# Row-tiled per-patch weight selection in interleaved bursts, with the paired-convolution fix-up moved to ScalarE and the middle-tap fills moved to GpSimd

A Trainium2 kernel in raw Bass, reviewed for correctness before it was run.

## The reference

~~~python
import numpy as np
import jax
import jax.numpy as jnp
def _softmax(x, axis=-1):
    return jax.nn.softmax(x, axis=axis)
def _gelu(x):
    return jax.nn.gelu(x, approximate=True)
def _silu(x):
    return jax.nn.silu(x)
def _sigmoid(x):
    return jax.nn.sigmoid(x)
def _layernorm(x, axis=-1, eps=1e-05):
    m = jnp.mean(x, axis=axis, keepdims=True)
    v = jnp.var(x, axis=axis, keepdims=True)
    return (x - m) / jnp.sqrt(v + eps)
def _scatter_add(tgt, idx, src, axis=0):
    return tgt.at[idx].add(src)
def _segment_sum(src, seg, n):
    return jax.ops.segment_sum(src, seg, n)
kernel_name = 'mk_conv_preact_d1_conv_nchw64_r2_faa51e'
def setup_inputs(seed: int=0):
    np.random.seed(seed)
    _w = jnp.asarray
    def _rec_inputs():
        import jax
        import jax.numpy as jnp
        _gk = jax.random.key(seed)
        x = 7.22e-05 + 1 * jax.random.normal(jax.random.fold_in(_gk, 1), (32, 32, 32, 32), jnp.float32)
        return x
    x = _rec_inputs()
    def _L0_conv_setup():
        import jax, jax.numpy as jnp
        import numpy as np
        PS = 8
        E = 8
        def patchify(x, ps):
            B, C, h, w = x.shape
            nv, nh = (h // ps, w // ps)
            xp = jnp.pad(x, ((0, 0), (0, 0), (1, 1), (1, 1)))
            k = ps + 2
            iv = jnp.arange(nv)[:, None] * ps + jnp.arange(k)[None, :]
            ih = jnp.arange(nh)[:, None] * ps + jnp.arange(k)[None, :]
            win = xp[:, :, iv[:, None, :, None], ih[None, :, None, :]]
            return win.reshape(B * nv * nh, C, k, k)
        def unpatchify(y, h, w, ps):
            y = y[:, :, 1:-1, 1:-1]
            nv, nh = (h // ps, w // ps)
            C = y.shape[1]
            p = y.reshape(-1, C, nv * nh, ps * ps)
            B = p.shape[0]
            p = p.transpose(0, 1, 3, 2)
            p = p.reshape(B, C, ps, ps, nv, nh)
            p = p.transpose(0, 1, 4, 2, 5, 3)
            return p.reshape(B, C, h, w)
        key = jax.random.key(seed)
        k1, k2, k3 = jax.random.split(key, 3)
        C = 32
        x = jax.random.normal(k1, (32, C, 32, 32), dtype=jnp.float32)
        Wg = jax.random.normal(k2, (C, E), dtype=jnp.float32) * 0.05
        bg = jnp.zeros((E,), dtype=jnp.float32)
        Wexp = jax.random.normal(k3, (E, C, C, 3, 3), dtype=jnp.float32) * 0.05
        bexp = jnp.zeros((E, C), dtype=jnp.float32)
        return {'x': x, 'Wg': Wg, 'bg': bg, 'Wexp': Wexp, 'bexp': bexp}
    _L0_conv_all = _L0_conv_setup()
    _L0_conv_in = {k: v for k, v in _L0_conv_all.items() if k in ('Wg', 'bg', 'Wexp', 'bexp')}
    del _L0_conv_all
    return {'x': x, 'L0_conv_Wg': _L0_conv_in['Wg'], 'L0_conv_bg': _L0_conv_in['bg'], 'L0_conv_Wexp': _L0_conv_in['Wexp'], 'L0_conv_bexp': _L0_conv_in['bexp']}
def reference(x, L0_conv_Wg, L0_conv_bg, L0_conv_Wexp, L0_conv_bexp):
    import jax
    import jax.numpy as jnp
    def _L0_conv_ref(x, Wg, bg, Wexp, bexp):
        import jax, jax.numpy as jnp
        import numpy as np
        PS = 8
        E = 8
        def patchify(x, ps):
            B, C, h, w = x.shape
            nv, nh = (h // ps, w // ps)
            xp = jnp.pad(x, ((0, 0), (0, 0), (1, 1), (1, 1)))
            k = ps + 2
            iv = jnp.arange(nv)[:, None] * ps + jnp.arange(k)[None, :]
            ih = jnp.arange(nh)[:, None] * ps + jnp.arange(k)[None, :]
            win = xp[:, :, iv[:, None, :, None], ih[None, :, None, :]]
            return win.reshape(B * nv * nh, C, k, k)
        def unpatchify(y, h, w, ps):
            y = y[:, :, 1:-1, 1:-1]
            nv, nh = (h // ps, w // ps)
            C = y.shape[1]
            p = y.reshape(-1, C, nv * nh, ps * ps)
            B = p.shape[0]
            p = p.transpose(0, 1, 3, 2)
            p = p.reshape(B, C, ps, ps, nv, nh)
            p = p.transpose(0, 1, 4, 2, 5, 3)
            return p.reshape(B, C, h, w)
        B, C, H, W = x.shape
        v_pad = PS - H % PS
        h_pad = PS - W % PS
        x = jnp.pad(x, ((0, 0), (0, 0), (0, v_pad), (0, h_pad)))
        h, w = (x.shape[2], x.shape[3])
        patched = patchify(x, PS)
        feat = patched.mean(axis=(2, 3))
        logits = feat @ Wg + bg
        probs = jax.nn.softmax(logits, axis=-1)
        routing = jax.nn.one_hot(jnp.argmax(logits, axis=-1), E, dtype=probs.dtype) * probs
        def expert(w_, b_):
            y = jax.lax.conv_general_dilated(patched, w_, (1, 1), 'SAME', dimension_numbers=('NCHW', 'OIHW', 'NCHW'))
            return jax.nn.relu(y + b_[None, :, None, None])
        outs = jax.vmap(expert)(Wexp, bexp)
        combined = jnp.einsum('ne,encij->ncij', routing, outs)
        y = unpatchify(combined, h, w, PS)
        return y[:, :, :H, :W]
    def _gn(v, G=32, eps=1e-05):
        B_, C_, H_, W_ = v.shape
        g = v.reshape(B_, G, C_ // G, H_, W_)
        m = jnp.mean(g, axis=(2, 3, 4), keepdims=True)
        s = jnp.var(g, axis=(2, 3, 4), keepdims=True)
        return ((g - m) / jnp.sqrt(s + eps)).reshape(v.shape)
    def _ln_c(v, eps=1e-06):
        m = jnp.mean(v, axis=1, keepdims=True)
        s = jnp.var(v, axis=1, keepdims=True)
        return (v - m) / jnp.sqrt(s + eps)
    def _ln_t(v, eps=1e-05):
        m = jnp.mean(v, axis=-1, keepdims=True)
        s = jnp.var(v, axis=-1, keepdims=True)
        return (v - m) / jnp.sqrt(s + eps)
    def _to_tokens(v):
        B_, C_, H_, W_ = v.shape
        return v.reshape(B_, C_, H_ * W_).transpose(0, 2, 1)
    def _from_tokens(t, like):
        B_, C_, H_, W_ = like.shape
        return t.transpose(0, 2, 1).reshape(B_, C_, H_, W_)
    x = x + _L0_conv_ref(_gn(x), L0_conv_Wg, L0_conv_bg, L0_conv_Wexp, L0_conv_bexp)
    return x
_drawn_inputs = setup_inputs
def setup_inputs(seed=0):
    import zlib
    import numpy as np
    out = dict(_drawn_inputs(seed))
    spreads = {'L0_conv_bg': (0.0, 0.1), 'L0_conv_bexp': (0.0, 0.8)}
    factors = {}
    for name, (base, spread) in spreads.items():
        noise = np.random.default_rng([zlib.crc32(name.encode()), seed]).standard_normal(out[name].shape)
        drawn = base * np.exp(spread * noise) if base else spread * noise
        out[name] = jnp.asarray(drawn.astype(out[name].dtype))
    for name, factor in factors.items():
        out[name] = (out[name] * factor).astype(out[name].dtype)
    return out
~~~

## The kernel before

This version passed the check below.

~~~python
from contextlib import ExitStack
import concourse.bass as bass
from concourse import mybir
B, C, H, W = 32, 32, 32, 32
E, TAPS, PS = 8, 3, 8
NB = 5
NP = NB * NB
KEEP = H // PS
GI, GROUPS = 4, B // 4
GN = GI * NP
PIX = PS * PS
WIN = PS + 2
PITCH = NB * PS + 2
KROWS = PS * WIN
KC = TAPS * C + 1
KP = KC + 1
KW = 128
NW = TAPS * C
WG = C // 16
PARTS = 3
LOT, LOTS = NB, NP // NB
CH = 5
CHUNKS = [(t, min(CH, NW - t)) for t in range(0, NW, CH)]
NCH = len(CHUNKS)
NCB = 4
XB = 4
SQ = 32
HALF = H * W // 2
C_ID, C_BG, C_CODE, C_OWNED, C_OWN, C_SPAN, C_END = 0, 64, 72, 200, 400, 656, 912
ROUTING_AT = ({11: "logits", 14: "select"}, {1: "logits", 5: "select"})
CHUNKS_AT = ((14, 17, 19, 22, 24), (7, 12, 14, 17, 19))
BURST = NCB
EARLY = 2
PART_LOTS = ((0, EARLY), (EARLY, LOTS))
READS = 2 * GI
PAIRED = (3, 4)
LATE_AT = {4: 2, 6: 3, 8: 4}
WARM_UP = (8, 4)
FULL_ROWS = KEEP * PS + 1
def group_order(g):
    has_next, steady = g + 1 < GROUPS, min(g, 1)
    chunks = [("chunk", c) for c in range(NCH)] if has_next else []
    order = []
    for n in range(NP):
        order.append(("conv", n))
        if n in ROUTING_AT[steady] and has_next:
            order.append((ROUTING_AT[steady][n],))
        if n in CHUNKS_AT[steady]:
            order += chunks[:BURST]
            chunks = chunks[BURST:]
    return order + chunks
def build(nc, x, gates, weights, consts, ones, out):
    fp32, bf16 = mybir.dt.float32, mybir.dt.bfloat16
    ALU, ACT, AX = mybir.AluOpType, mybir.ActivationFunctionType, mybir.AxisListType
    with ExitStack() as ctx:
        def sb(name, shape, dt=fp32):
            return ctx.enter_context(nc.sbuf_tensor(name, shape, dt))
        def bank(name, banks=1):
            return ctx.enter_context(nc.psum_tensor(name, [128, 512 * banks], fp32))
        def sem(name):
            return ctx.enter_context(nc.semaphore(name))
        XG = [sb(f"XG{u}", [128, GN, KROWS]) for u in range(2)]
        WS = [sb(f"WS{u}", [128, 2, NW, GN // 2]) for u in range(2)]
        XT = [sb(f"XT{i}", [128, H * W]) for i in range(XB)]
        XN = sb("XN", [128, PITCH * PITCH])
        WIND = sb("WIND", [128, NP * WIN * WIN])
        YT = sb("YT", [128, 2, NP * C])
        BLK = sb("BLK", [128, H * W])
        WPF = sb("WPF", [128, NW * KP + KW - KP], bf16)
        CONST = sb("CONST", [128, C_END])
        GATE = sb("GATE", [128, 2 * E * NP])
        STATS = sb("STATS", [128, 12])
        MV = sb("MV", [128, 2])
        VAR, LN, ROOT, RSTD, NEWT = (sb(n, [128, 1]) for n in ("VAR", "LN", "ROOT", "RSTD", "NEWT"))
        SUMS = sb("SUMS", [128, NP])
        ROWS = sb("ROWS", [128, PITCH, NB])
        SHARE = sb("SHARE", [128, 2 * E])
        LOGIT, LMINUS, LEXP, LCODE = (sb(n, [128, E]) for n in ("LOGIT", "LMINUS", "LEXP", "LCODE"))
        LMAX, LSUM, LPICK, PROB = (sb(n, [128, 1]) for n in ("LMAX", "LSUM", "LPICK", "PROB"))
        HOT = sb("HOT", [128, 128], bf16)
        HOTT = sb("HOTT", [128, GN], bf16)
        PTWO = sb("PTWO", [128, 2])
        PBM = [sb(f"PBM{i}", [128, KEEP * W]) for i in range(2)]
        def wide(co, kx):
            at = (co * TAPS + kx) * KP
            return WPF[:, at:at + KW]
        IDB = CONST[:].bitcast(bf16)[:, 2 * C_ID:2 * C_ID + 128]
        BG = CONST[0:GN, C_BG:C_BG + E]
        WROW = WG * TAPS * KP
        spare = XG[1][:].rearrange("p n k -> p (n k)")
        W0 = spare[:, 0:WROW]
        WPART = spare[:, 1024:1024 + PARTS * WROW // 2].bitcast(bf16).rearrange("p (t f) -> p t f", t=PARTS)
        conv_bank = [bank(f"conv_bank{i}") for i in range(NCB)]
        chunk_bank = [bank(f"chunk_bank{i}") for i in range(NCB)]
        windows_dram = [nc.dram_tensor(f"windows{u}", (GI * C * NP, WIN * WIN), fp32).ap() for u in range(2)]
        x_loaded = [sem(f"x_loaded{i}") for i in range(XB)]
        w_loaded, const_loaded, gate_loaded = sem("w_loaded"), sem("const_loaded"), sem("gate_loaded")
        half_loaded = [sem(f"half_loaded{h}") for h in range(2)]
        rest_ready, part_ready, wp_loaded = sem("rest_ready"), sem("part_ready"), sem("wp_loaded")
        wind_zeroed, pads_set, wp_zeroed = sem("wind_zeroed"), sem("pads_set"), sem("wp_zeroed")
        ones_set = [sem(f"ones_set{u}") for u in range(2)]
        chain = sem("chain")
        var_ready, ln_done, root_ready = sem("var_ready"), sem("ln_done"), sem("root_ready")
        normalised = sem("normalised")
        strip_ready, windows_written = sem("strip_ready"), sem("windows_written")
        share_ready = sem("share_ready")
        early_filled, late_filled = sem("early_filled"), sem("late_filled")
        part_loaded = [[sem(f"part_loaded{u}_{part}") for part in range(2)] for u in range(2)]
        logits_done = sem("logits_done")
        centred, exp_done = sem("centred"), sem("exp_done")
        onehot_ready, select_done, select_copied = sem("onehot_ready"), sem("select_done"), sem("select_copied")
        prob_ready, prob_done, prob_copied = sem("prob_ready"), sem("prob_done"), sem("prob_copied")
        chunk_done, chunk_copied, chunk_copied_dve = sem("chunk_done"), sem("chunk_copied"), sem("chunk_copied_dve")
        conv_done, lot_turned = sem("conv_done"), sem("lot_turned")
        out_ready, out_stored = sem("out_ready"), sem("out_stored")
        x_rows = x.rearrange("(g b) c h w -> g (b c) (h w)", b=GI)
        out_rows = out.rearrange("(g b) c h w -> g (b c) (h w)", b=GI)
        def middle_tap(u, lot):
            first, middle, third = (XG[u][ky * C:(ky + 1) * C].rearrange("p (b n) k -> p b n k", b=GI)
                                    [:, :, lot * LOT:(lot + 1) * LOT] for ky in range(TAPS))
            return [(middle[:, :, :, 0:KROWS - WIN], first[:, :, :, WIN:KROWS]),
                    (middle[:, :, :, KROWS - WIN:KROWS], third[:, :, :, KROWS - 2 * WIN:KROWS - WIN])]
        def copied(g, c):
            if g > 0:
                return chunk_copied, NCH // 2 + (g - 1) * NCH + c + 1
            return (chunk_copied_dve if c % 2 else chunk_copied), c // 2 + 1
        def x_arrived(g):
            return x_loaded[g % XB], 32 * (g // XB + (g % XB > 0))
        def writes_done(g):
            return 16 * KEEP * (g + 1)
        def weights_of(g, c):
            t, n = CHUNKS[c]
            return (WS[g % 2][0:KC, :, t:t + n, :].rearrange("p i t j -> p t i j"),
                    chunk_bank[c % NCB][0:KC, 0:n * GN].rearrange("p (t i j) -> p t i j", i=2, j=GN // 2))
        def weights_at(g, kx, b, n, images):
            half = GN // 2
            at = b % 2 * NW * half + kx * half + b // 2 * NP + n
            return bass.AP(WS[g % 2], at, [[NW * GN, KC], [TAPS * half, images * C]])
        def window_copies():
            area, row = WIN * WIN, NP * WIN * WIN
            copies = [(bass.AP(WIND, KEEP * area, [[row, 128], [NB * area, KEEP], [WIN, WIN]]),
                       bass.AP(XN, KEEP * PS, [[PITCH * PITCH, 128], [PS * PITCH, KEEP], [PITCH, WIN]])),
                      (bass.AP(WIND, KEEP * NB * area, [[row, 128], [area, NB], [1, WIN]]),
                       bass.AP(XN, KEEP * PS * PITCH, [[PITCH * PITCH, 128], [PS, NB], [1, WIN]]))]
            copies += [(bass.AP(WIND, v * NB * area, [[row, 128], [area, KEEP], [WIN, WIN], [1, WIN]]),
                        bass.AP(XN, v * PS * PITCH, [[PITCH * PITCH, 128], [PS, KEEP], [PITCH, WIN], [1, WIN]]))
                       for v in range(KEEP)]
            return copies
        block = ctx.enter_context(nc.Block())
        @block.sync
        def _(sp):
            def load_x(g):
                for h in range(2):
                    half = slice(h * HALF, (h + 1) * HALF)
                    sp.dma_start(XT[g % XB][:, half], x_rows[g][:, half]
                                 ).then_inc(half_loaded[h] if g == 0 else x_loaded[g % XB], 16)
            def write_strip(g, v):
                u, last = g % 2, NP if v == KEEP - 1 else (v + 1) * NB
                if g > 1 and v == 0:
                    for part in range(2):
                        sp.wait_ge(part_loaded[u][part], 16 * READS * (g // 2))
                sp.wait_ge(strip_ready, g * KEEP + v + 1)
                sp.dma_start(windows_dram[u].rearrange("(p k) w -> p k w", k=NP)[:, v * NB:last, :],
                             WIND[:, v * NB * WIN * WIN:last * WIN * WIN].rearrange("p (k w) -> p k w", w=WIN * WIN)
                             ).then_inc(windows_written, 16)
            def write_windows(g):
                for v in range(KEEP):
                    write_strip(g, v)
            def read_patches(g):
                u = g % 2
                sp.wait_ge(windows_written, writes_done(g))
                for part, (lo, hi) in enumerate(PART_LOTS):
                    if g > 1:
                        sp.wait_ge(conv_done, LOTS * (g - 2) + hi)
                    for b in range(GI):
                        some = slice(b * NP + lo * LOT, b * NP + hi * LOT)
                        for ky in (0, 2):
                            sp.dma_start(XG[u][ky * C:(ky + 1) * C, some],
                                         windows_dram[u].rearrange("(n j) w -> j n w", j=C)
                                         [:, some, ky * WIN:ky * WIN + KROWS]
                                         ).then_inc(part_loaded[u][part], 16)
            def stores(g):
                for q in range(2):
                    sp.wait_ge(out_ready, g * 2 + q + 1)
                    sp.dma_start(out_rows[g][:, q * HALF:(q + 1) * HALF],
                                 XT[g % XB][:, q * HALF:(q + 1) * HALF]).then_inc(out_stored, 16)
            def spread(part):
                sp.wait_ge(part_ready, part + 1)
                if part == 0:
                    sp.wait_ge(wp_zeroed, 1)
                sp.dma_start(WPF[part * E:(part + 1) * E, 0:NW * KP],
                             WPART[:, part, :]).then_inc(wp_loaded, 16)
            def set_ones(u):
                sp.dma_start(XG[u][TAPS * C:KC].rearrange("p n k -> p (n k)"), ones).then_inc(ones_set[u], 16)
            load_x(0)
            set_ones(0)
            spread(0)
            load_x(1)
            spread(1)
            write_strip(0, 0)
            spread(2)
            for v in range(1, KEEP):
                write_strip(0, v)
            read_patches(0)
            load_x(2)
            write_windows(1)
            sp.wait_ge(wp_loaded, 16 * PARTS)
            set_ones(1)
            read_patches(1)
            load_x(3)
            for g in range(GROUPS):
                if g > 0:
                    stores(g - 1)
                if g > 0 and g + XB - 1 < GROUPS:
                    sp.wait_ge(out_stored, 32 * g)
                    load_x(g + XB - 1)
                if g + 2 < GROUPS:
                    write_windows(g + 2)
                    read_patches(g + 2)
            stores(GROUPS - 1)
            sp.wait_ge(out_stored, 32 * GROUPS)
        @block.gpsimd
        def _(pool):
            nc.gpsimd.memset(WPF[:].bitcast(fp32), 0.0).then_inc(wp_zeroed, 1)
            area = WIN * WIN
            edges = (bass.AP(WIND, KEEP * area, [[NP * area, 128], [NB * area, KEEP], [1, area]]),
                     WIND[:, KEEP * NB * area:NP * area])
            for part in range(PARTS - 1):
                pool.wait_ge(part_ready, part + 1)
                if part == 1:
                    pool.wait_ge(normalised, 1)
                nc.gpsimd.tensor_tensor(W0, W0, WPART[:, part, :], ALU.subtract).then_inc(rest_ready, 1)
                if part == 0:
                    for edge in edges:
                        nc.gpsimd.memset(edge, 0.0).then_inc(wind_zeroed, 1)
            pool.wait_ge(rest_ready, PARTS - 1)
            nc.gpsimd.tensor_copy(WPART[:, PARTS - 1, :], W0).then_inc(part_ready, 1)
            for g in range(1, GROUPS):
                pool.wait_ge(part_loaded[g % 2][0], 16 * READS * (g // 2 + 1))
                for lot in range(EARLY):
                    for to, source in middle_tap(g % 2, lot):
                        last = nc.gpsimd.tensor_copy(to, source)
                    last.then_inc(early_filled, 1)
        @block.vector
        def _(dve):
            steps = [0]
            def then_next(ins):
                steps[0] += 1
                ins.then_inc(chain, 1)
                dve.wait_ge(chain, steps[0])
            def statistics(g):
                if g > 0:
                    dve.wait_ge(*x_arrived(g))
                for h in range(2):
                    if g == 0:
                        dve.wait_ge(half_loaded[h], 16)
                    last = nc.vector.bn_stats(STATS[:, 6 * h:6 * h + 6], XT[g % XB][:, HALF * h:HALF * (h + 1)])
                then_next(last)
                then_next(nc.vector.bn_aggr(MV[:], STATS[:]))
                nc.vector.tensor_scalar(VAR[:], MV[:, 1:2], 1e-5, None, ALU.add).then_inc(var_ready, 1)
            def deviation(g):
                dve.wait_ge(root_ready, g + 1)
                then_next(nc.vector.scalar_tensor_tensor(NEWT[:], ROOT[:], ROOT[:], VAR[:], ALU.mult, ALU.mult))
                then_next(nc.vector.tensor_scalar(NEWT[:], NEWT[:], -0.5, 1.5, ALU.mult, ALU.add))
                then_next(nc.vector.tensor_tensor(RSTD[:], ROOT[:], NEWT[:], ALU.mult))
            def normalise(g):
                if g > 0:
                    dve.wait_ge(strip_ready, KEEP * g)
                inside = bass.AP(XN, PITCH + 1, [[PITCH * PITCH, 128], [PITCH, H], [1, W]])
                nc.vector.tensor_scalar(inside, XT[g % XB][:].rearrange("p (h w) -> p h w", w=W),
                                        MV[:, 0:1], RSTD[:],
                                        ALU.subtract, ALU.mult).then_inc(normalised, 1)
                dve.wait_ge(normalised, g + 1)
            def windows(g):
                dve.wait_ge(windows_written, writes_done(g - 1))
                copies = window_copies()
                for to, source in copies[:2]:
                    nc.vector.tensor_copy(to, source)
                for to, source in copies[2:]:
                    nc.vector.tensor_copy(to, source).then_inc(strip_ready, 1)
            def sums(g):
                then_next(nc.vector.tensor_reduce(
                    ROWS[:, 0:FULL_ROWS, :],
                    bass.AP(XN, 0, [[PITCH * PITCH, 128], [PITCH, FULL_ROWS], [PS, NB], [1, WIN]]), AX.X, ALU.add))
                then_next(nc.vector.tensor_reduce(
                    SUMS[:].rearrange("p (v h) -> p v h", v=NB),
                    bass.AP(ROWS, 0, [[PITCH * NB, 128], [PS * NB, NB], [1, NB], [NB, WIN]]), AX.X, ALU.add))
                product = BLK[:, 0:2 * E * NP].rearrange("p (e k) -> p e k", k=NP)
                then_next(nc.vector.tensor_tensor(product, bass.AP(SUMS, 0, [[NP, 128], [0, 2 * E], [1, NP]]),
                                                  GATE[:].rearrange("p (e k) -> p e k", k=NP), ALU.mult))
                nc.vector.tensor_reduce(SHARE[:], product, AX.X, ALU.add).then_inc(share_ready, 1)
            def routing(g):
                dve.wait_ge(logits_done, g + 1)
                then_next(nc.vector.scalar_tensor_tensor(LOGIT[0:GN], chunk_bank[0][0:GN, 0:E],
                                                         1.0 / (WIN * WIN), BG, ALU.mult, ALU.add))
                then_next(nc.vector.tensor_reduce(LMAX[0:GN], LOGIT[0:GN], AX.X, ALU.max))
                nc.vector.tensor_scalar(LMINUS[0:GN], LOGIT[0:GN], LMAX[0:GN], None,
                                        ALU.subtract).then_inc(centred, 1)
                dve.wait_ge(centred, g + 1)
                then_next(nc.vector.scalar_tensor_tensor(LCODE[0:GN], LMINUS[0:GN], 0.0,
                                                         CONST[0:GN, C_CODE:C_CODE + E], ALU.is_ge, ALU.mult))
                then_next(nc.vector.tensor_reduce(LPICK[0:GN], LCODE[0:GN], AX.X, ALU.min))
                nc.vector.tensor_scalar(HOT[0:GN], CONST[0:GN, C_CODE:C_CODE + 128], LPICK[0:GN], None, ALU.is_equal).then_inc(onehot_ready, 1)
                dve.wait_ge(exp_done, g + 1)
                nc.vector.reciprocal(PROB[0:GN], LSUM[0:GN]).then_inc(prob_ready, 1)
            def selection(g):
                dve.wait_ge(select_done, g + 1)
                nc.vector.tensor_copy(HOTT[:], chunk_bank[1][:, 0:GN]).then_inc(select_copied, 1)
            def probabilities(g):
                dve.wait_ge(prob_done, g + 1)
                nc.vector.tensor_copy(PTWO[:], chunk_bank[3][:, 0:2]).then_inc(prob_copied, 1)
            def prob_map(g):
                dve.wait_ge(prob_copied, g + 1)
                span = [CONST[:, C_SPAN + KEEP * W * i:C_SPAN + KEEP * W * (i + 1)] for i in range(2)]
                then_next(nc.vector.tensor_scalar(PBM[g % 2][:], span[0], PTWO[:, 0:1], None, ALU.mult))
                then_next(nc.vector.scalar_tensor_tensor(PBM[g % 2][:], span[1], PTWO[:, 1:2], PBM[g % 2][:],
                                                         ALU.mult, ALU.add))
            def early_lots(g):
                u = g % 2
                dve.wait_ge(part_loaded[u][0], 16 * READS * (g // 2 + 1))
                for lot in range(EARLY):
                    for to, source in middle_tap(u, lot):
                        last = nc.vector.tensor_copy(to, source)
                    last.then_inc(early_filled, 1)
            def turn_lot(g, lot):
                at = g * LOTS + lot
                dve.wait_ge(conv_done, at + 1)
                to = bass.AP(YT, lot * LOT * C, [[2 * NP * C, 128], [C, LOT], [NP * C, 2], [1, C]])
                then_next(nc.vector.transpose(to, conv_bank[at % NCB][:, 0:LOT * PIX].rearrange("p (n s q) -> p n s q", s=2, q=SQ)
                                    ))
                for b in range(1, GI, 2):
                    some = slice(b * C, (b + 1) * C)
                    pairs = len(PAIRED)
                    to = YT[some, :, (lot * LOT + PAIRED[0]) * C:(lot * LOT + PAIRED[0] + pairs) * C
                            ].rearrange("p s (n c) -> p n s c", c=C)
                    last = nc.vector.transpose(to, conv_bank[at % NCB][some, LOT * PIX:(LOT + pairs) * PIX]
                                               .rearrange("p (n s q) -> p n s q", s=2, q=SQ))
                last.then_inc(lot_turned, 1)
            def finish(g):
                dve.wait_ge(lot_turned, (g + 1) * LOTS)
                blocks = bass.AP(YT, 0, [[2 * NP * C, 128], [NB, KEEP], [1, KEEP], [NP * C, 2], [NP, C]])
                then_next(nc.vector.transpose(
                    bass.AP(BLK, 0, [[H * W, 128], [PS * W, KEEP], [PS, KEEP], [W, PS], [1, PS]]), blocks))
                for v in range(KEEP):
                    prob = bass.AP(PBM[g % 2], v * W, [[KEEP * W, 128], [0, PS], [1, W]])
                    strip = BLK[:, v * PS * W:(v + 1) * PS * W].rearrange("p (i h) -> p i h", i=PS)
                    last = nc.vector.scalar_tensor_tensor(strip, strip, 0.0, prob, ALU.max, ALU.mult)
                then_next(last)
                for q in range(2):
                    rows = XT[g % XB][:, q * HALF:(q + 1) * HALF]
                    nc.vector.tensor_tensor(rows, BLK[:, q * HALF:(q + 1) * HALF], rows, ALU.add).then_inc(out_ready, 1)
            def first_chunk(c):
                dve.wait_ge(chunk_done, c + 1)
                to, source = weights_of(0, c)
                nc.vector.tensor_copy(to, source).then_inc(chunk_copied_dve, 1)
            for region in (XN[:], HOT[:], ROWS[:]):
                nc.vector.memset(region, 0.0).then_inc(pads_set, 1)
            statistics(0)
            deviation(0)
            dve.wait_ge(pads_set, 3)
            normalise(0)
            dve.wait_ge(gate_loaded, 16)
            sums(0)
            statistics(1)
            dve.wait_ge(const_loaded, 16)
            routing(0)
            selection(0)
            for c in range(1, NCH, 2):
                first_chunk(c)
            early_lots(0)
            probabilities(0)
            prob_map(0)
            deviation(1)
            normalise(1)
            sums(1)
            windows(1)
            for g in range(GROUPS):
                if g + 1 < GROUPS:
                    routing(g + 1)
                if g + 2 < GROUPS:
                    statistics(g + 2)
                if g + 1 < GROUPS:
                    selection(g + 1)
                    probabilities(g + 1)
                if g > 0:
                    finish(g - 1)
                if g + 1 < GROUPS:
                    prob_map(g + 1)
                turn_lot(g, 0)
                if g + 2 < GROUPS:
                    deviation(g + 2)
                    normalise(g + 2)
                    windows(g + 2)
                turn_lot(g, 1)
                if g + 2 < GROUPS:
                    sums(g + 2)
                turn_lot(g, 2)
                turn_lot(g, 3)
                turn_lot(g, 4)
            finish(GROUPS - 1)
        @block.scalar
        def _(act):
            def root(g):
                act.wait_ge(var_ready, g + 1)
                nc.scalar.activation(LN[:], VAR[:], ACT.Ln).then_inc(ln_done, 1)
                act.wait_ge(ln_done, g + 1)
                nc.scalar.activation(ROOT[:], LN[:], ACT.Exp, scale=-0.5).then_inc(root_ready, 1)
            def exponent(g):
                act.wait_ge(centred, g + 1)
                nc.scalar.activation(LEXP[0:GN], LMINUS[0:GN], ACT.Exp, accum_out=LSUM[0:GN]).then_inc(exp_done, 1)
            def chunk(g, c):
                act.wait_ge(chunk_done, g * NCH + c + 1)
                to, source = weights_of(g, c)
                nc.scalar.copy(to, source).then_inc(chunk_copied, 1)
            def late_lot(g, lot):
                act.wait_ge(part_loaded[g % 2][1], 16 * READS * (g // 2 + 1))
                for to, source in middle_tap(g % 2, lot):
                    last = nc.scalar.copy(to, source)
                last.then_inc(late_filled, 1)
            act.dma_start(W0, weights).then_inc(w_loaded, 16)
            nc.scalar.preload_act_table_set("natural_log_exp_and_others")
            act.dma_start(CONST[:], consts).then_inc(const_loaded, 16)
            act.dma_start(GATE[:], gates).then_inc(gate_loaded, 16)
            act.wait_ge(w_loaded, 16)
            nc.scalar.copy(WPART[:, 0, :], W0).then_inc(part_ready, 1)
            root(0)
            act.wait_ge(rest_ready, 1)
            nc.scalar.copy(WPART[:, 1, :], W0).then_inc(part_ready, 1)
            act.wait_ge(wind_zeroed, 2)
            act.wait_ge(normalised, 1)
            copies = window_copies()
            for to, source in copies[:2]:
                nc.scalar.copy(to, source)
            for to, source in copies[2:]:
                nc.scalar.copy(to, source).then_inc(strip_ready, 1)
            root(1)
            exponent(0)
            for c in range(0, NCH, 2):
                chunk(0, c)
            for g in range(GROUPS):
                for step in group_order(g):
                    if step[0] == "logits":
                        exponent(g + 1)
                        if g + 2 < GROUPS:
                            root(g + 2)
                    elif step[0] == "conv" and step[1] in LATE_AT:
                        late_lot(g, LATE_AT[step[1]])
                    elif step[0] == "chunk":
                        chunk(g + 1, step[1])
        @block.tensor
        def _(pe):
            def logits(g):
                pe.wait_ge(share_ready, g + 1)
                for i in range(2):
                    last = nc.tensor.matmul(chunk_bank[0][0:GN, 0:E],
                                            CONST[:, C_OWNED + GN * i:C_OWNED + GN * (i + 1)],
                                            SHARE[:, E * i:E * (i + 1)], start=i == 0, stop=i == 1)
                last.then_inc(logits_done, 1)
            def select(g):
                pe.wait_ge(onehot_ready, g + 1)
                nc.tensor.matmul(chunk_bank[1][:, 0:GN], HOT[0:GN, :], IDB[0:GN, 0:GN],
                                 start=True, stop=True).then_inc(select_done, 1)
            def probabilities(g):
                pe.wait_ge(prob_ready, g + 1)
                if g > 0:
                    pe.wait_ge(prob_copied, g)
                for i in range(2):
                    last = nc.tensor.matmul(chunk_bank[3][:, i:i + 1],
                                            CONST[0:GN, C_OWN + 128 * i:C_OWN + 128 * (i + 1)],
                                            PROB[0:GN], start=True, stop=True)
                last.then_inc(prob_done, 1)
            def chunk(g, c):
                t, n = CHUNKS[c]
                if c == 0:
                    pe.wait_ge(select_copied, g + 1)
                if c == 3 and g > 0:
                    pe.wait_ge(prob_copied, g + 1)
                if c >= NCB:
                    pe.wait_ge(*copied(g, c - NCB))
                for j in range(n):
                    co, kx = divmod(t + j, TAPS)
                    last = nc.tensor.matmul(chunk_bank[c % NCB][:, j * GN:(j + 1) * GN],
                                            wide(co, kx), HOTT[:], start=True, stop=True)
                last.then_inc(chunk_done, 1)
            def conv(g, n):
                at = g * LOTS + n // LOT
                paired = n % LOT in PAIRED
                for kx in range(TAPS):
                    for half in range(2 if paired else 0):
                        first = 2 * half * NP + n
                        here = n % LOT * PIX
                        across = (LOT + PAIRED.index(n % LOT)) * PIX - here
                        o = bass.AP(conv_bank[at % NCB], half * 2 * C * 512 + here, [[512, 2 * C], [across, 2], [1, PIX]])
                        taps = bass.AP(XG[g % 2], first * KROWS + kx,
                                       [[GN * KROWS, KC], [NP * KROWS, 2], [WIN, PS], [1, PS]])
                        last = nc.tensor.matmul(o, weights_at(g, kx, 2 * half, n, 2), taps, start=kx == 0, stop=kx == TAPS - 1)
                    for b in range(0 if paired else GI):
                        patch = b * NP + n
                        o = conv_bank[at % NCB][b * C:(b + 1) * C, n % LOT * PIX:(n % LOT + 1) * PIX]
                        taps = bass.AP(XG[g % 2], patch * KROWS + kx, [[GN * KROWS, KC], [WIN, PS], [1, PS]])
                        last = nc.tensor.matmul(o, weights_at(g, kx, b, n, 1), taps,
                                                start=kx == 0, stop=kx == TAPS - 1)
                return last
            def warm_up(times):
                wide = CONST[:].bitcast(bf16)
                for _ in range(times):
                    nc.tensor.matmul(conv_bank[NCB - 1][:], wide[:, 0:128], wide[:, 0:512], start=True, stop=True)
            pe.wait_ge(const_loaded, 16)
            pe.wait_ge(normalised, 1)
            warm_up(WARM_UP[0])
            logits(0)
            warm_up(WARM_UP[1])
            select(0)
            pe.wait_ge(wp_loaded, 16 * PARTS)
            for c in range(NCH):
                chunk(0, c)
            for g in range(GROUPS):
                for c in (NCH - 2, NCH - 1):
                    pe.wait_ge(*copied(g, c))
                if g == 0:
                    probabilities(0)
                if g < 2:
                    pe.wait_ge(ones_set[g], 16)
                for step in group_order(g):
                    if step[0] == "conv":
                        n = step[1]
                        at = g * LOTS + n // LOT
                        if n % LOT == 0 and n < EARLY * LOT:
                            pe.wait_ge(early_filled, g * EARLY + n // LOT + 1)
                        if n % LOT == 0 and n >= EARLY * LOT:
                            pe.wait_ge(late_filled, g * (LOTS - EARLY) + (n // LOT - EARLY + 1))
                        if n % LOT == 0 and at >= NCB:
                            pe.wait_ge(lot_turned, at - NCB + 1)
                        last = conv(g, n)
                        if n % LOT == LOT - 1:
                            last.then_inc(conv_done, 1)
                    elif step[0] == "logits":
                        logits(g + 1)
                    elif step[0] == "select":
                        select(g + 1)
                        probabilities(g + 1)
                    else:
                        chunk(g + 1, step[1])
def constants(bg):
    import numpy as np
    c = np.zeros((128, C_END), np.float32)
    one = np.float32(1.0).view(np.uint32) >> 16
    order = np.arange(GN).reshape(GI // 2, 2, NP).transpose(1, 0, 2).reshape(-1)
    c[0:GN, C_ID:C_ID + GN // 2] = np.ascontiguousarray(np.eye(GN)[:, order] * one, np.uint16).view(np.float32)
    c[:, C_BG:C_BG + E] = bg
    for b in range(GI):
        for ch in range(C):
            p, first = b * C + ch, NP * ch // C
            for i in range(2):
                if first + i < NP:
                    c[b * NP + first + i, C_OWN + 128 * i + p] = 1.0
                    c[p, C_OWNED + GN * i + b * NP + first + i] = 1.0
                for v in range(KEEP):
                    for h in range(KEEP):
                        own = (NP * ch + NB * v + h) // C == first + i
                        at = C_SPAN + KEEP * W * i + v * W + h * PS
                        c[p, at:at + PS] = float(own)
    c[:, C_CODE:C_CODE + 128] = 1.0
    for part in range(PARTS):
        c[:, C_CODE + part * E:C_CODE + (part + 1) * E] = np.arange(E) - E
    return c
def gate_layout(wg):
    import numpy as np
    m = NP * np.arange(C)[:, None] + np.arange(NP)[None, :]
    second = m // C - m[:, :1] // C
    rows = np.transpose(wg[m % C], (0, 2, 1))
    out = np.stack([np.where((second == i)[:, None, :], rows, np.float32(0)) for i in range(2)], 1)
    return np.ascontiguousarray(np.tile(out.reshape(C, 2 * E * NP), (GI, 1)), np.float32)
def weight_layout(wexp, bexp):
    import numpy as np
    out = np.zeros((E, C, TAPS, KP), np.float32)
    out[:, :, :, 0:TAPS * C] = np.transpose(wexp, (0, 1, 4, 3, 2)).reshape(E, C, TAPS, TAPS * C)
    out[:, :, 0, TAPS * C] = bexp
    return out.reshape(E * C // WG, WG * TAPS * KP)
def kernel(x, L0_conv_Wg, L0_conv_bg, L0_conv_Wexp, L0_conv_bexp):
    import numpy as np
    import concourse.bacc as bacc
    from concourse.bass_utils import run_bass_kernel_spmd
    nc = bacc.Bacc("TRN2", target_bir_lowering=False, num_devices=1)
    given = {"x": x, "gates": gate_layout(np.asarray(L0_conv_Wg)),
             "weights": weight_layout(np.asarray(L0_conv_Wexp), np.asarray(L0_conv_bexp))}
    arrays = {name: np.ascontiguousarray(a) for name, a in given.items()}
    arrays["consts"] = constants(np.asarray(L0_conv_bg))
    arrays["ones"] = np.ones((1, GN * KROWS), np.float32)
    args = [nc.dram_tensor(name, a.shape, mybir.dt.from_np(a.dtype), kind="ExternalInput").ap()
            for name, a in arrays.items()]
    out = nc.dram_tensor("out", (B, C, H, W), mybir.dt.float32, kind="ExternalOutput").ap()
    build(nc, *args, out)
    result = run_bass_kernel_spmd(nc, [arrays], core_ids=[0])
    return result.results[0]["out"]
~~~

## The change

The expert weights are re-laid so that each of four 32-partition strips holds the three bf16 parts of eight output channels. Selecting weights per patch then becomes K=32 matmuls in four row tiles, each writing its own PSUM bank and interleaved within a burst so that they overlap. Only one patch per lot is still convolved in image pairs. ScalarE shifts its odd-image result into place inside PSUM, so VectorE evacuates a lot with a single transpose. GpSimd takes most of the middle-tap fills, and a few dummy matmuls keep the PE clock warm.

~~~diff
--- before.py
+++ after.py
@@ -19,24 +19,26 @@
 WG = C // 16
 PARTS = 3
 LOT, LOTS = NB, NP // NB
 CH = 5
-CHUNKS = [(t, min(CH, NW - t)) for t in range(0, NW, CH)]
+NCB = 4
+STRIP = NW // NCB
+CHUNKS = [(STRIP * r + t, min(CH, STRIP - t)) for t in range(0, STRIP, CH) for r in range(NCB)]
 NCH = len(CHUNKS)
-NCB = 4
 XB = 4
 SQ = 32
 HALF = H * W // 2
 C_ID, C_BG, C_CODE, C_OWNED, C_OWN, C_SPAN, C_END = 0, 64, 72, 200, 400, 656, 912
 ROUTING_AT = ({11: "logits", 14: "select"}, {1: "logits", 5: "select"})
-CHUNKS_AT = ((14, 17, 19, 22, 24), (7, 12, 14, 17, 19))
+CHUNKS_AT = ((14, 17, 19, 22, 24), (7, 11, 14, 17, 20))
 BURST = NCB
 EARLY = 2
 PART_LOTS = ((0, EARLY), (EARLY, LOTS))
 READS = 2 * GI
-PAIRED = (3, 4)
-LATE_AT = {4: 2, 6: 3, 8: 4}
+PAIRED = (4,)
+LATE, LATE_AT = 3, 8
 WARM_UP = (8, 4)
+KICK, KICK_BURST, KICK_LAST = 4, 1, 5
 FULL_ROWS = KEEP * PS + 1
 def group_order(g):
     has_next, steady = g + 1 < GROUPS, min(g, 1)
     chunks = [("chunk", c) for c in range(NCH)] if has_next else []
@@ -65,9 +67,9 @@
         XN = sb("XN", [128, PITCH * PITCH])
         WIND = sb("WIND", [128, NP * WIN * WIN])
         YT = sb("YT", [128, 2, NP * C])
         BLK = sb("BLK", [128, H * W])
-        WPF = sb("WPF", [128, NW * KP + KW - KP], bf16)
+        WPF = sb("WPF", [128, STRIP * KP + KW - KP], bf16)
         CONST = sb("CONST", [128, C_END])
         GATE = sb("GATE", [128, 2 * E * NP])
         STATS = sb("STATS", [128, 12])
         MV = sb("MV", [128, 2])
@@ -80,11 +82,11 @@
         HOT = sb("HOT", [128, 128], bf16)
         HOTT = sb("HOTT", [128, GN], bf16)
         PTWO = sb("PTWO", [128, 2])
         PBM = [sb(f"PBM{i}", [128, KEEP * W]) for i in range(2)]
-        def wide(co, kx):
-            at = (co * TAPS + kx) * KP
-            return WPF[:, at:at + KW]
+        def wide(t):
+            r, at = t // STRIP, t % STRIP * KP
+            return WPF[r * C:(r + 1) * C, at:at + KW]
         IDB = CONST[:].bitcast(bf16)[:, 2 * C_ID:2 * C_ID + 128]
         BG = CONST[0:GN, C_BG:C_BG + E]
         WROW = WG * TAPS * KP
         spare = XG[1][:].rearrange("p n k -> p (n k)")
@@ -103,16 +105,17 @@
         var_ready, ln_done, root_ready = sem("var_ready"), sem("ln_done"), sem("root_ready")
         normalised = sem("normalised")
         strip_ready, windows_written = sem("strip_ready"), sem("windows_written")
         share_ready = sem("share_ready")
-        early_filled, late_filled = sem("early_filled"), sem("late_filled")
+        early_filled, late_filled, pool_filled = sem("early_filled"), sem("late_filled"), sem("pool_filled")
         part_loaded = [[sem(f"part_loaded{u}_{part}") for part in range(2)] for u in range(2)]
         logits_done = sem("logits_done")
         centred, exp_done = sem("centred"), sem("exp_done")
         onehot_ready, select_done, select_copied = sem("onehot_ready"), sem("select_done"), sem("select_copied")
         prob_ready, prob_done, prob_copied = sem("prob_ready"), sem("prob_done"), sem("prob_copied")
         chunk_done, chunk_copied, chunk_copied_dve = sem("chunk_done"), sem("chunk_copied"), sem("chunk_copied_dve")
         conv_done, lot_turned = sem("conv_done"), sem("lot_turned")
+        lot_shifted = sem("lot_shifted")
         out_ready, out_stored = sem("out_ready"), sem("out_stored")
         x_rows = x.rearrange("(g b) c h w -> g (b c) (h w)", b=GI)
         out_rows = out.rearrange("(g b) c h w -> g (b c) (h w)", b=GI)
         def middle_tap(u, lot):
@@ -127,8 +130,16 @@
         def x_arrived(g):
             return x_loaded[g % XB], 32 * (g // XB + (g % XB > 0))
         def writes_done(g):
             return 16 * KEEP * (g + 1)
+        def pool_lots(g):
+            return [lot for lot in range(LOTS) if lot != LATE and (g > 0 or lot >= EARLY)]
+        def filled(g, lot):
+            if lot == LATE:
+                return late_filled, g + 1
+            if g == 0 and lot < EARLY:
+                return early_filled, lot + 1
+            return pool_filled, sum(len(pool_lots(i)) for i in range(g)) + pool_lots(g).index(lot) + 1
         def weights_of(g, c):
             t, n = CHUNKS[c]
             return (WS[g % 2][0:KC, :, t:t + n, :].rearrange("p i t j -> p t i j"),
                     chunk_bank[c % NCB][0:KC, 0:n * GN].rearrange("p (t i j) -> p t i j", i=2, j=GN // 2))
@@ -187,9 +198,10 @@
             def spread(part):
                 sp.wait_ge(part_ready, part + 1)
                 if part == 0:
                     sp.wait_ge(wp_zeroed, 1)
-                sp.dma_start(WPF[part * E:(part + 1) * E, 0:NW * KP],
+                row = STRIP * KP + KW - KP
+                sp.dma_start(bass.AP(WPF, part * row, [[4 * row, NCB * E], [1, STRIP * KP]]),
                              WPART[:, part, :]).then_inc(wp_loaded, 16)
             def set_ones(u):
                 sp.dma_start(XG[u][TAPS * C:KC].rearrange("p n k -> p (n k)"), ones).then_inc(ones_set[u], 16)
             load_x(0)
@@ -234,14 +246,14 @@
                     for edge in edges:
                         nc.gpsimd.memset(edge, 0.0).then_inc(wind_zeroed, 1)
             pool.wait_ge(rest_ready, PARTS - 1)
             nc.gpsimd.tensor_copy(WPART[:, PARTS - 1, :], W0).then_inc(part_ready, 1)
-            for g in range(1, GROUPS):
-                pool.wait_ge(part_loaded[g % 2][0], 16 * READS * (g // 2 + 1))
-                for lot in range(EARLY):
+            for g in range(GROUPS):
+                for lot in pool_lots(g):
+                    pool.wait_ge(part_loaded[g % 2][lot >= EARLY], 16 * READS * (g // 2 + 1))
                     for to, source in middle_tap(g % 2, lot):
                         last = nc.gpsimd.tensor_copy(to, source)
-                    last.then_inc(early_filled, 1)
+                    last.then_inc(pool_filled, 1)
         @block.vector
         def _(dve):
             steps = [0]
             def then_next(ins):
@@ -297,9 +309,9 @@
                 nc.vector.tensor_scalar(LMINUS[0:GN], LOGIT[0:GN], LMAX[0:GN], None,
                                         ALU.subtract).then_inc(centred, 1)
                 dve.wait_ge(centred, g + 1)
                 then_next(nc.vector.scalar_tensor_tensor(LCODE[0:GN], LMINUS[0:GN], 0.0,
-                                                         CONST[0:GN, C_CODE:C_CODE + E], ALU.is_ge, ALU.mult))
+                                                         bass.AP(CONST, C_CODE, [[C_END, GN], [4, E]]), ALU.is_ge, ALU.mult))
                 then_next(nc.vector.tensor_reduce(LPICK[0:GN], LCODE[0:GN], AX.X, ALU.min))
                 nc.vector.tensor_scalar(HOT[0:GN], CONST[0:GN, C_CODE:C_CODE + 128], LPICK[0:GN], None, ALU.is_equal).then_inc(onehot_ready, 1)
                 dve.wait_ge(exp_done, g + 1)
                 nc.vector.reciprocal(PROB[0:GN], LSUM[0:GN]).then_inc(prob_ready, 1)
@@ -323,20 +335,12 @@
                         last = nc.vector.tensor_copy(to, source)
                     last.then_inc(early_filled, 1)
             def turn_lot(g, lot):
                 at = g * LOTS + lot
-                dve.wait_ge(conv_done, at + 1)
+                dve.wait_ge(lot_shifted, at + 1)
                 to = bass.AP(YT, lot * LOT * C, [[2 * NP * C, 128], [C, LOT], [NP * C, 2], [1, C]])
-                then_next(nc.vector.transpose(to, conv_bank[at % NCB][:, 0:LOT * PIX].rearrange("p (n s q) -> p n s q", s=2, q=SQ)
-                                    ))
-                for b in range(1, GI, 2):
-                    some = slice(b * C, (b + 1) * C)
-                    pairs = len(PAIRED)
-                    to = YT[some, :, (lot * LOT + PAIRED[0]) * C:(lot * LOT + PAIRED[0] + pairs) * C
-                            ].rearrange("p s (n c) -> p n s c", c=C)
-                    last = nc.vector.transpose(to, conv_bank[at % NCB][some, LOT * PIX:(LOT + pairs) * PIX]
-                                               .rearrange("p (n s q) -> p n s q", s=2, q=SQ))
-                last.then_inc(lot_turned, 1)
+                nc.vector.transpose(to, conv_bank[at % NCB][:, 0:LOT * PIX].rearrange("p (n s q) -> p n s q", s=2, q=SQ)
+                                    ).then_inc(lot_turned, 1)
             def finish(g):
                 dve.wait_ge(lot_turned, (g + 1) * LOTS)
                 blocks = bass.AP(YT, 0, [[2 * NP * C, 128], [NB, KEEP], [1, KEEP], [NP * C, 2], [NP, C]])
                 then_next(nc.vector.transpose(
@@ -416,8 +420,15 @@
                 act.wait_ge(part_loaded[g % 2][1], 16 * READS * (g // 2 + 1))
                 for to, source in middle_tap(g % 2, lot):
                     last = nc.scalar.copy(to, source)
                 last.then_inc(late_filled, 1)
+            def shift_lot(g, lot):
+                at, pairs = g * LOTS + lot, len(PAIRED)
+                act.wait_ge(conv_done, at + 1)
+                for b in range(1, GI, 2):
+                    rows = conv_bank[at % NCB][b * C:(b + 1) * C]
+                    last = nc.scalar.copy(rows[:, (LOT - pairs) * PIX:LOT * PIX], rows[:, LOT * PIX:(LOT + pairs) * PIX])
+                last.then_inc(lot_shifted, 1)
             act.dma_start(W0, weights).then_inc(w_loaded, 16)
             nc.scalar.preload_act_table_set("natural_log_exp_and_others")
             act.dma_start(CONST[:], consts).then_inc(const_loaded, 16)
             act.dma_start(GATE[:], gates).then_inc(gate_loaded, 16)
@@ -438,14 +449,16 @@
             for c in range(0, NCH, 2):
                 chunk(0, c)
             for g in range(GROUPS):
                 for step in group_order(g):
+                    if step[0] == "conv" and step[1] % LOT == LOT - 1:
+                        shift_lot(g, step[1] // LOT)
                     if step[0] == "logits":
                         exponent(g + 1)
                         if g + 2 < GROUPS:
                             root(g + 2)
-                    elif step[0] == "conv" and step[1] in LATE_AT:
-                        late_lot(g, LATE_AT[step[1]])
+                    elif step == ("conv", LATE_AT):
+                        late_lot(g, LATE)
                     elif step[0] == "chunk":
                         chunk(g + 1, step[1])
         @block.tensor
         def _(pe):
@@ -468,21 +481,35 @@
                     last = nc.tensor.matmul(chunk_bank[3][:, i:i + 1],
                                             CONST[0:GN, C_OWN + 128 * i:C_OWN + 128 * (i + 1)],
                                             PROB[0:GN], start=True, stop=True)
                 last.then_inc(prob_done, 1)
-            def chunk(g, c):
+            def chunk(g, c, some=None):
                 t, n = CHUNKS[c]
-                if c == 0:
+                r = c % NCB
+                for j in range(n) if some is None else (some,):
+                    last = nc.tensor.matmul(chunk_bank[r][:, j * GN:(j + 1) * GN], wide(t + j),
+                                            HOTT[r * C:(r + 1) * C], start=True, stop=True)
+                    if j == n - 1:
+                        last.then_inc(chunk_done, 1)
+            def burst(g, s):
+                if s == 0:
                     pe.wait_ge(select_copied, g + 1)
-                if c == 3 and g > 0:
-                    pe.wait_ge(prob_copied, g + 1)
-                if c >= NCB:
-                    pe.wait_ge(*copied(g, c - NCB))
-                for j in range(n):
-                    co, kx = divmod(t + j, TAPS)
-                    last = nc.tensor.matmul(chunk_bank[c % NCB][:, j * GN:(j + 1) * GN],
-                                            wide(co, kx), HOTT[:], start=True, stop=True)
-                last.then_inc(chunk_done, 1)
+                    if g > 0:
+                        pe.wait_ge(prob_copied, g + 1)
+                chunks = range(s * NCB, (s + 1) * NCB)
+                if g == 0:
+                    for c in chunks:
+                        if s > 0:
+                            pe.wait_ge(*copied(g, c - NCB))
+                        chunk(g, c)
+                    return
+                if s > 0:
+                    pe.wait_ge(*copied(g, s * NCB - 1))
+                if s == KICK_BURST:
+                    warm_up(KICK, chunk_bank[0])
+                for j in range(CHUNKS[chunks[0]][1]):
+                    for c in chunks:
+                        chunk(g, c, j)
             def conv(g, n):
                 at = g * LOTS + n // LOT
                 paired = n % LOT in PAIRED
                 for kx in range(TAPS):
@@ -500,21 +527,21 @@
                         taps = bass.AP(XG[g % 2], patch * KROWS + kx, [[GN * KROWS, KC], [WIN, PS], [1, PS]])
                         last = nc.tensor.matmul(o, weights_at(g, kx, b, n, 1), taps,
                                                 start=kx == 0, stop=kx == TAPS - 1)
                 return last
-            def warm_up(times):
+            def warm_up(times, into=conv_bank[NCB - 1]):
                 wide = CONST[:].bitcast(bf16)
                 for _ in range(times):
-                    nc.tensor.matmul(conv_bank[NCB - 1][:], wide[:, 0:128], wide[:, 0:512], start=True, stop=True)
+                    nc.tensor.matmul(into[:], wide[:, 0:128], wide[:, 0:512], start=True, stop=True)
             pe.wait_ge(const_loaded, 16)
             pe.wait_ge(normalised, 1)
             warm_up(WARM_UP[0])
             logits(0)
             warm_up(WARM_UP[1])
             select(0)
             pe.wait_ge(wp_loaded, 16 * PARTS)
-            for c in range(NCH):
-                chunk(0, c)
+            for s in range(NCH // NCB):
+                burst(0, s)
             for g in range(GROUPS):
                 for c in (NCH - 2, NCH - 1):
                     pe.wait_ge(*copied(g, c))
                 if g == 0:
@@ -524,24 +551,24 @@
                 for step in group_order(g):
                     if step[0] == "conv":
                         n = step[1]
                         at = g * LOTS + n // LOT
-                        if n % LOT == 0 and n < EARLY * LOT:
-                            pe.wait_ge(early_filled, g * EARLY + n // LOT + 1)
-                        if n % LOT == 0 and n >= EARLY * LOT:
-                            pe.wait_ge(late_filled, g * (LOTS - EARLY) + (n // LOT - EARLY + 1))
+                        if n % LOT == 0:
+                            pe.wait_ge(*filled(g, n // LOT))
                         if n % LOT == 0 and at >= NCB:
                             pe.wait_ge(lot_turned, at - NCB + 1)
                         last = conv(g, n)
                         if n % LOT == LOT - 1:
                             last.then_inc(conv_done, 1)
+                        if g == GROUPS - 1 and n == KICK_LAST:
+                            warm_up(KICK, chunk_bank[0])
                     elif step[0] == "logits":
                         logits(g + 1)
                     elif step[0] == "select":
                         select(g + 1)
                         probabilities(g + 1)
-                    else:
-                        chunk(g + 1, step[1])
+                    elif step[1] % NCB == 0:
+                        burst(g + 1, step[1] // NCB)
 def constants(bg):
     import numpy as np
     c = np.zeros((128, C_END), np.float32)
     one = np.float32(1.0).view(np.uint32) >> 16
@@ -560,10 +587,11 @@
                         own = (NP * ch + NB * v + h) // C == first + i
                         at = C_SPAN + KEEP * W * i + v * W + h * PS
                         c[p, at:at + PS] = float(own)
     c[:, C_CODE:C_CODE + 128] = 1.0
-    for part in range(PARTS):
-        c[:, C_CODE + part * E:C_CODE + (part + 1) * E] = np.arange(E) - E
+    for r in range(NCB):
+        for part in range(PARTS):
+            c[:, C_CODE + r * C + part:C_CODE + (r + 1) * C:4] = np.arange(E) - E
     return c
 def gate_layout(wg):
     import numpy as np
     m = NP * np.arange(C)[:, None] + np.arange(NP)[None, :]
@@ -572,11 +600,12 @@
     out = np.stack([np.where((second == i)[:, None, :], rows, np.float32(0)) for i in range(2)], 1)
     return np.ascontiguousarray(np.tile(out.reshape(C, 2 * E * NP), (GI, 1)), np.float32)
 def weight_layout(wexp, bexp):
     import numpy as np
-    out = np.zeros((E, C, TAPS, KP), np.float32)
-    out[:, :, :, 0:TAPS * C] = np.transpose(wexp, (0, 1, 4, 3, 2)).reshape(E, C, TAPS, TAPS * C)
-    out[:, :, 0, TAPS * C] = bexp
+    out = np.zeros((NCB, E, C // NCB, TAPS, KP), np.float32)
+    taps = np.transpose(wexp, (0, 1, 4, 3, 2)).reshape(E, NCB, C // NCB, TAPS, TAPS * C)
+    out[..., 0:TAPS * C] = np.swapaxes(taps, 0, 1)
+    out[..., 0, TAPS * C] = np.swapaxes(bexp.reshape(E, NCB, C // NCB), 0, 1)
     return out.reshape(E * C // WG, WG * TAPS * KP)
 def kernel(x, L0_conv_Wg, L0_conv_bg, L0_conv_Wexp, L0_conv_bexp):
     import numpy as np
     import concourse.bacc as bacc
~~~

## The check

The check is the build for the chip, then a run in the instruction-level simulator with its race detector on. The run must end, and the outputs must be finite and agree with the reference within bounds. The ways it can end:

A. it passes
B. a data race: two accesses to the same memory (SBUF, PSUM or DRAM) that nothing orders, a PSUM bank conflict among them
C. a semaphore race: a wait that different increments can meet, or an increment or clear that is not ordered with a wait and can change what the wait sees
D. deadlock or hang: instructions wait on each other for ever, whether the build finds the cycle, the simulator stops, or the run times out
E. NaN or inf turns up in an output or on the way
F. wrong values: finite, but they differ from the reference by more than the check allows
G. a read of memory that was never written or still holds another tile's data, or an access out of bounds
H. the build refuses the kernel: no space, an operand or instruction that the hardware rules do not allow, or a check of the builder such as low-precision accumulation
I. the chip stops the program with an error

## The review, before the run

**Weight layout.** `weight_layout` gives rows (r, e, four rows of 588), so each (r, e) is 2352 = 24·98 elements. `spread` writes through `bass.AP(WPF, part * row, [[4 * row, NCB * E], [1, STRIP * KP]])` with `row` = 2382, the width of WPF. The data lands on partition 32r+4e+part.

`constants` puts e−8 in code columns 32r+4e+part, eight entries per slice, and leaves 4e+3 at 1.0. `LCODE` reads codes with step 4, giving −8..−1. `LPICK` never equals 1.0, so rows 4e+3 of HOTT are zero, and the memset also zeroes those WPF rows. `wide(t)` ends at 23·98+128 = 2382, in bounds. The index t = 24r+3co'+kx equals 3co+kx, which `weights_at` expects.

**Row tiles.** Operands start at partitions 0/32/64/96. Strip r writes only `chunk_bank[r]`, so no two row tiles share a bank. The Trainium skill's "TensorE: Matmul & The Clock Gate" page allows those starts. The largest chunk output is 500 columns.

**Chunk counts.** CHUNKS has 20 entries: four bursts of n=5 and one of n=4, equal within a burst. Interleaved issue still raises `chunk_done` in order c, c+1, c+2, c+3, at j = n−1. For g>0, burst s waits `copied(g, s * NCB - 1)`, and ScalarE copies in order, so all four banks are free. Burst 0 waits `select_copied` and `prob_copied`, which covers banks 0, 1 and 3. Bank 2 is covered by the waits for chunks 18 and 19 at group start.

**Dummy matmuls.** The kick at s=1 writes bank 0 after chunk 3 is copied. The last kick, at g=7, n=5, follows the wait for chunks 18 and 19. Every chunk matmul starts fresh, so nothing leaks. The CONST operands were already used by the old warm-up.

**Paired convolution.** For n%5=4, `here`=256 and `across`=64, so the output is columns 256–383. Odd images have their result at 320–383. `shift_lot` copies it to 256–319 on partitions 32–63 and 96–127, fp32, without overlap. The order is `conv_done` → ScalarE → `lot_shifted` → VectorE → `lot_turned` → PE, with one increment per lot in each.

**Removed `then_next` in `turn_lot`.** YT is guarded by `lot_turned` in `finish`. The BLK, MV, VAR and XN hazards still have chain, `normalised`, `strip_ready`, `logits_done` or `lot_turned` waits. In the last trip, `finish(7)` waits `lot_turned` ≥ 40, which orders it after `finish(6)`.

**Middle taps.** `pool_lots` gives 2 lots at g=0 and 4 afterwards, and `filled` counts the same. Lot 3 raises `late_filled` once per group. `early_filled` is now raised only by VectorE, twice. XG reuse is ordered by SP's `conv_done` waits before each part's DMAs, then `part_loaded`. Part 0 covers lots 0–1 and part 1 covers lots 2–4. The g+2 increments cannot satisfy a wait meant for g, because `conv_done` requires g's fills.

**Deadlock.** In a steady group ScalarE runs exponent/root, shift 0, burst 0, late lot, shift 1, burst 1, burst 2 after shift 2, and so on. PE needs lot 3 at n=15, and ScalarE fills it right after burst 0 (n=7). PE at n=20 needs lot 0 turned, and its shift sits at n=4, ahead of every chunk copy. VectorE reaches `turn_lot(g, 0)` needing PE only up to n=5. At g=0, routing is at 11 and 14, and PE first needs a turned lot at n=20. In its loop over the groups GpSimd waits only on `part_loaded`. No cycle was found.

**Least trusted.** The `spread` destination steps four partitions in dim 0. The three DMAs are unordered among themselves and interleave by partition. They touch disjoint bytes, and dim 0 is the right place for a partition step. Existing unordered fills of interleaved lots already passed, so the detector appears exact rather than box-based. A refusal of the step, or a false overlap, remains possible.

A 0.86, B 0.04, C 0.01, D 0.02, E 0.01, F 0.02, G 0.01, H 0.03, I 0.00
Forecast: A

## The result

The version passed the check. It also gave the right result on a Trainium2 chip.

## Why

The change holds because each moved job kept a full producer-to-consumer wait, and because three tables (weight rows, code columns, chunk list) were re-laid to agree.

**Strips and banks.** `CHUNKS` loops `t` outside and `r` inside, so chunk c starts in strip c % 4. `wide(t)` takes partitions from `t // STRIP`, `HOTT[r * C:(r + 1) * C]` takes them from `c % NCB`, and the bank is `chunk_bank[r]`. All three agree, and no two row tiles write one bank. With the two loops swapped, `t // STRIP` and `c % NCB` would differ for 12 of the 20 chunks, so the two operands of those matmuls would start on different partitions.

**Weights and codes.** `spread` puts part p of expert e, strip r, on partition 32r+4e+p. `constants` puts e−8 in the matching code column. The partitions 4e+3 keep code 1.0, which `LPICK` (−8 to −1) never equals, and `wp_zeroed` orders their zeroing before the DMAs. Leaving the eight codes in consecutive columns would have selected wrong rows. `wide(23)` ends at 23·98+128 = 2382, the width of `WPF`. Without the `KW - KP` tail it would have run past the row.

**Bursts.** Each burst has four chunks of equal length (5, or 4 in the last), so the j-outer loop still raises `chunk_done` in chunk order. For g > 0, `pe.wait_ge(*copied(g, s * NCB - 1))` waits for the last chunk of the previous burst. ScalarE copies in order, so all four banks are free, and `warm_up(KICK, chunk_bank[0])` comes after that wait. Waiting only on the first chunk would have let PE overwrite three banks not yet known to be copied. Group 0 splits its copies between two engines and keeps one wait per chunk. For g > 0, burst 0 relies on `select_copied`, `prob_copied` and the group-start waits for chunks 18 and 19.

**Paired result.** For n % 5 = 4, the odd images' result is in columns 320–383. `shift_lot` moves it to 256–319 after `conv_done`. VectorE then waits for `lot_shifted`, and PE waits for `lot_turned` four lots later. Had VectorE kept waiting on `conv_done`, nothing would have kept it from running beside the copy in one bank. The increment sits on the second of two copies. `late_lot` in the version before used the same form and passed.

**Middle taps.** `filled` counts GpSimd's lots as 2 in group 0 and 4 in each later group, exactly as `pool_lots` issues them. Reuse of `XG` passes through SP's `conv_done` wait and then `part_loaded`. The index `[lot >= EARLY]` matches `PART_LOTS`. Waiting on part 0 for every lot would have left nothing to order the copies of lots 2 and 4 after the loads of their rows.

**Progress.** In ScalarE's order, `shift_lot(g, 0)` stands at n = 4, before any chunk copy. The late lot at n = 8 stands before PE's need at n = 15. PE first needs a lot of group g turned at n = 20. VectorE's `turn_lot(g, 0)` comes after selection and probabilities, which need PE only to n = 5 (n = 14 in group 0).

**Not settled.** The slips above were not run. The evidence does not say how the race detector judges the three unordered `spread` DMAs, only that it did not object. Nothing shown says whether the change is faster.

## On a chip

This version also gave the right result on a Trainium2 chip, so for that run the question is closed. The Trainium skill's page "PSUM — Partial Sum Buffer" says that two engines in one bank and quadrant at once raise an error and can corrupt data. The order that keeps ScalarE's in-bank shift, VectorE's transpose and PE apart rests on the semaphores in the code, and a single chip run does not measure their margin.

## The review in hindsight

The forecast was right. The deciding steps were the bank argument ("Strip r writes only `chunk_bank[r]`, so no two row tiles share a bank"), the burst argument ("ScalarE copies in order, so all four banks are free") and the engine-order walk under "Deadlock". Each was tied to names or trip numbers in the code.

Two steps were thinner. "The order is `conv_done` → ScalarE → `lot_shifted` → VectorE" counts one increment per lot, but does not remark that it sits on the second of two copies. It therefore leans on ScalarE finishing in order, which the earlier `late_lot` and window copies already did.

For the least trusted place, "the detector appears exact rather than box-based" was inferred from older interleaved fills. It was marked as open, and the pass is consistent with it without proving it.

## What to carry to other kernels

When a matmul is cut into row tiles, check that the partitions of both operands and the output bank (or quadrant) come from the same strip index, and that no two concurrent row tiles write the same bank and quadrant. When chunks are issued interleaved, recheck that completion increments still come in chunk order and that one wait covers every bank of the burst. When a job moves to another engine, recount its semaphore trip by trip and place its slot in that engine's program before the consumer needs it.
